# A change to a kernel

A Trainium2 kernel in Tile for eight cores. Each change is traced through the code before it is run; then its result is given, and at the end why.

## The inputs

From the reference program:

~~~python
kernel_name = 'mk_perceiver_d1_seqx_r4_138c11'
~~~

The reference program's inputs, by name, type and shape, before any split over the cores:

~~~text
x: bfloat16 [32, 64, 256]
ctx_1024: bfloat16 [32, 1601, 256]
L0_xattn_Wq: bfloat16 [256, 256]
L0_xattn_bq: bfloat16 [256]
L0_xattn_Wk: bfloat16 [256, 256]
L0_xattn_bk: bfloat16 [256]
L0_xattn_Wv: bfloat16 [256, 256]
L0_xattn_bv: bfloat16 [256]
L0_xattn_Wp: bfloat16 [256, 256]
L0_xattn_bp: bfloat16 [256]
L0_attn_attn_circuit_params: bfloat16 [16, 16]
L0_attn_ffn_circuit_params: bfloat16 [16]
L0_attn_w1: bfloat16 [1024, 16]
L0_attn_b1: bfloat16 [1024]
L0_attn_w2: bfloat16 [256, 1024]
L0_attn_b2: bfloat16 [256]
L0_attn_gamma1: bfloat16 [256]
L0_attn_beta1: bfloat16 [256]
L0_attn_gamma2: bfloat16 [256]
L0_attn_beta2: bfloat16 [256]
L0_ffn_sg: bfloat16 [704, 256]
L0_ffn_su: bfloat16 [704, 256]
L0_ffn_sd: bfloat16 [256, 704]
L0_ffn_rg: bfloat16 [7, 704, 256]
L0_ffn_ru: bfloat16 [7, 704, 256]
L0_ffn_rd: bfloat16 [7, 256, 704]
L0_ffn_wr: bfloat16 [7, 256]
L0_ffn_rb: bfloat16 [7]
~~~

## The kernel

This version passes the check below.

~~~python
import collections
import math
import ml_dtypes
import numpy as np
import concourse.bass as bass
from concourse import mybir
FP = mybir.dt.float32
BF = mybir.dt.bfloat16
HF = mybir.dt.float16
I32 = mybir.dt.int32
U32 = mybir.dt.uint32
AF = mybir.ActivationFunctionType
OP = mybir.AluOpType
AX = mybir.AxisListType
PSUM = bass.MemoryType.PSUM
NB = 4
NK = 1601
NKF = NB * NK
D = 256
E = 8
I = 704
EPS = 1e-5
MAGIC = 12582912.0
SIN_SCALE = -6.2831845
SIN_BIAS = 1.570796
INV_2PI = 1.0 / (2 * math.pi)
Z_LO = 1e-30
Z_HI = 1e30
SHARD = ("core_a", "core_b", "hbm")
def input_shard_spec():
    return {"x": (SHARD, None, None), "ctx_1024": (SHARD, None, None)}
def key_tiles():
    tiles = []
    for b in range(NB):
        for t in range(13):
            tiles.append((b, t, b * NK + t * 128, 128 if t < 12 else NK - 12 * 128))
    return tiles
def kernel(tc, ins, outs):
    nc = tc.nc
    x = ins["x"]
    ctx = ins["ctx_1024"]
    out = outs[0]
    Wq, Wk, Wv, Wp = (ins["L0_xattn_W" + c] for c in "qkvp")
    bq, bv, bp = (ins["L0_xattn_b" + c] for c in "qvp")
    eye = np.eye(128)
    mask4 = 4.0 * (np.arange(128)[:, None] // 16 == np.arange(8)[None, :])
    cb_np = eye.astype(ml_dtypes.bfloat16)
    ch_np = np.concatenate([eye, mask4], axis=1).astype(np.float16)
    cf_np = np.concatenate([eye, np.tile(np.arange(8)[None], (128, 1))], axis=1).astype(np.float32)
    ch_d = nc.inline_tensor(ch_np, name="const_hf")
    cb_d = nc.inline_tensor(cb_np, name="const_bf")
    cf_d = nc.inline_tensor(cf_np, name="const_fp")
    import contextlib
    with contextlib.ExitStack() as st:
        con = st.enter_context(tc.tile_pool(name="con", bufs=1))
        wk = st.enter_context(tc.tile_pool(name="wk", bufs=2))
        pp_s = st.enter_context(tc.tile_pool(name="pps", bufs=5, space=PSUM))
        pp_u = st.enter_context(tc.tile_pool(name="ppu", bufs=1, space=PSUM))
        pp = st.enter_context(tc.tile_pool(name="pp", bufs=2, space=PSUM))
        def PJ(dt=FP, n=512):
            return pp.tile([128, n], dt, tag="pj", name="pj")
        manual = {mybir.EngineType.PE, mybir.EngineType.Activation, mybir.EngineType.DVE, mybir.EngineType.Pool}
        st.enter_context(tc.manual_schedule(engines=manual))
        xt = con.tile([128, 2, D], BF, name="xt")
        nc.sync.dma_start(out=xt[:], in_=x[:, :, :].flatten().rearrange("(t p d) -> p t d", t=2, p=128))
        cb = con.tile([128, 128], BF, name="cb")
        nc.scalar.dma_start(out=cb[:], in_=cb_d[:, :])
        def load_sq(t, w, eng):
            eng.dma_start(out=t, in_=w[:, :].rearrange("(k p) c -> p k c", p=128))
            return t
        def new_PT():
            return wk.tile([128, 512], BF, name="PT", bufs=12)
        stage = [new_PT()[:].rearrange("p (k c) -> p k c", k=2) for _ in range(4)]
        Wk_s = load_sq(stage[0], Wk, nc.scalar)
        chc = con.tile([128, 136], HF, name="chc")
        nc.scalar.dma_start(out=chc[:], in_=ch_d[:, :])
        ident = cb[:, 0:128]
        identh = chc[:, 0:128]
        mask4c = chc[:, 128:136]
        def load_T(name, w):
            r, c = w.shape
            t = con.tile([128, c // 128, r], BF, name=name)
            nc.sync.dma_start_transpose(out=t[:], in_=w[:, :])
            return t
        bq_c = con.tile([128, 2], BF, name="bq_c")
        nc.scalar.dma_start(out=bq_c[:], in_=bq[:].rearrange("(k p) -> p k", p=128), allow_slow_non_contiguous=True)
        ctxf = ctx[:, :, :].flatten().rearrange("(n d) -> n d", d=D)
        ctxT = [wk.tile([128, 2, 1616], BF, name="ctxT", bufs=4) for b in range(NB)]
        coff = [0, 0, 0, 15]
        def load_ctx(b, lo, hi):
            r0 = b * NK - coff[b]
            nc.sync.dma_start_transpose(out=ctxT[b][:, :, lo:hi], in_=ctxf[r0 + lo : r0 + hi, :])
        load_ctx(0, 0, 400)
        Wq_s = load_sq(stage[1], Wq, nc.sync)
        Wv_s = load_sq(stage[2], Wv, nc.sync)
        load_ctx(0, 400, 1616)
        for b in range(1, NB):
            load_ctx(b, 0, 1616)
        Vp = con.tile([128, 52, 16, 17], HF, name="Vp")
        nc.vector.memset(Vp[:, :, :, 16:17], 1.0)
        halfpi = con.tile([128, 1], FP, name="halfpi")
        nc.gpsimd.memset(halfpi[:], SIN_BIAS)
        neghalf = con.tile([128, 1], FP, name="neghalf")
        nc.gpsimd.memset(neghalf[:], -0.5)
        ones_r = con.tile([1, 128], BF, name="ones_r")
        nc.gpsimd.memset(ones_r[:], 1.0)
        w2T = load_T("w2T", ins["L0_attn_w2"])
        GU = [con.tile([128, 2, 2 * I], BF, name=f"GU{e}") for e in range(6)]
        for e in range(2):
            t = wk.tile([128, 2, 1616], BF, name="ctxT", bufs=4)
            GU.append(t[:].rearrange("p k n -> p (k n)")[:, 0 : 4 * I].rearrange("p (k n) -> p k n", k=2))
        DT = con.tile([128, 6, E * D], BF, name="DT")
        rd = ins["L0_ffn_rd"][:, :, :].rearrange("e h i -> (e h) i")
        def load_down(e, f):
            nc.sync.dma_start_transpose(out=DT[:, 0:5, e * D : f * D], in_=rd[(e - 1) * D : (f - 1) * D, 0:640])
            nc.sync.dma_start_transpose(out=DT[:, 5:6, e * D : f * D], in_=rd[(e - 1) * D : (f - 1) * D, 576:704])
        for e in range(E):
            g = ins["L0_ffn_sg"][:, :] if e == 0 else ins["L0_ffn_rg"][e - 1]
            u = ins["L0_ffn_su"][:, :] if e == 0 else ins["L0_ffn_ru"][e - 1]
            nc.sync.dma_start_transpose(out=GU[e][:, :, 0:704], in_=g)
            nc.sync.dma_start_transpose(out=GU[e][:, :, 704:768], in_=u[640:704, :])
            nc.sync.dma_start_transpose(out=GU[e][:, :, 768:1408], in_=u[0:640, :])
            if e == 0:
                nc.sync.dma_start_transpose(out=DT[:, 0:5, 0:D], in_=ins["L0_ffn_sd"][:, 0:640])
                nc.sync.dma_start_transpose(out=DT[:, 5:6, 0:D], in_=ins["L0_ffn_sd"][:, 576:704])
            if e in (1, 4):
                load_down(e, 4 if e == 1 else 8)
        def transpose_to(dst, src, idn, eng, dt):
            ps = PJ(dt, 512 if dt == FP else 1024)
            k, m = src.shape
            nc.tensor.transpose(ps[:m, :k], src, idn[:k, :k])
            eng(dst, ps[:m, :k])
        vcopy = lambda o, i: nc.vector.tensor_copy(o, i)
        acopy = lambda o, i: nc.scalar.copy(o, i)
        def ln_stats(src, cycles=False):
            s6 = wk.tile([128, 6], FP, name="s6")
            nc.vector.bn_stats(out=s6[:], in_=src)
            mv = wk.tile([128, 2], FP, name="mv")
            nc.vector.bn_aggr(out=mv[:], in_=s6[:])
            ve = wk.tile([128, 1], FP, name="ve")
            nc.vector.tensor_scalar(
                out=ve[:], in0=mv[:, 1:2], scalar1=EPS, scalar2=4 * math.pi**2 if cycles else 1.0, op0=OP.add, op1=OP.mult
            )
            rs = wk.tile([128, 1], FP, name="rs")
            nc.gpsimd.tensor_tensor(out=rs[:], in0=ve[:], in1=neghalf[:], op=OP.pow)
            return mv, rs
        def normalize(dst, src, mv, rs):
            nc.vector.tensor_scalar(out=dst, in0=src, scalar1=mv[:, 0:1], scalar2=rs[:], op0=OP.subtract, op1=OP.mult)
        def square_T(name, src, eng):
            t = con.tile([128, 2, D], BF, name=name)
            ps = PJ(BF, 1024)
            for k in range(2):
                for ro in range(2):
                    nc.tensor.transpose(
                        ps[:, k * D + ro * 128 : k * D + (ro + 1) * 128], src[:, ro, k * 128 : (k + 1) * 128], ident
                    )
            eng(t[:].rearrange("p k r -> p (k r)"), ps[:, 0 : 2 * D])
            return t
        xnT = con.tile([128, 2, 256], HF, name="xnT")
        qT = con.tile([128, 2, 256], HF, name="qT")
        bq_f = con.tile([128, 2], FP, name="bq_f")
        Qbd = [con.tile([128, 2, 512], HF, name=f"Qbd{b}") for b in range(NB)]
        xs_ = [ln_stats(xt[:, tt, :]) for tt in range(2)]
        WkT = square_T("WkT", Wk_s, vcopy)
        WqT = square_T("WqT", Wq_s, acopy)
        def q_norm(tt):
            xn = wk.tile([128, D], HF, name="xn", bufs=1)
            normalize(xn[:], xt[:, tt, :], *xs_[tt])
            ps = PJ(HF, 1024)
            for k in range(2):
                nc.tensor.transpose(ps[:, k * 128 : (k + 1) * 128], xn[:, k * 128 : (k + 1) * 128], identh)
            nc.vector.tensor_copy(
                xnT[:, :, tt * 128 : (tt + 1) * 128], ps[:, 0:256].rearrange("p (k t) -> p k t", k=2)
            )
        def q_proj(tt, dc):
            ps = PJ()
            tk = slice(tt * 128, (tt + 1) * 128)
            for k in range(2):
                nc.tensor.matmul(
                    ps[:, 0:128], lhsT=WqT[:, k, dc * 128 : (dc + 1) * 128], rhs=xnT[:, k, tk],
                    start=k == 0, stop=k == 1,
                )
            if tt == 0:
                nc.vector.scalar_tensor_tensor(
                    out=Qbd[0][:, dc, :].rearrange("p (h q) -> p h q", h=8),
                    in0=ps[:, 0:64].unsqueeze(1).to_broadcast([128, 8, 64]), scalar=bq_f[:, dc : dc + 1],
                    in1=mask4c.unsqueeze(2).to_broadcast([128, 8, 64]), op0=OP.add, op1=OP.mult,
                )
            nc.vector.tensor_scalar(
                out=qT[:, dc, tk], in0=ps[:, 0:128], scalar1=bq_f[:, dc : dc + 1], scalar2=None, op0=OP.add
            )
        def q_blocks(b):
            for dc in range(2):
                nc.gpsimd.tensor_tensor(
                    out=Qbd[b][:, dc, :].rearrange("p (h q) -> p h q", h=8),
                    in0=qT[:, dc, b * 64 : (b + 1) * 64].unsqueeze(1).to_broadcast([128, 8, 64]),
                    in1=mask4c.unsqueeze(2).to_broadcast([128, 8, 64]),
                    op=OP.mult,
                )
        kT = con.tile([128, 2, NKF + 64], HF, name="kT")
        nc.gpsimd.memset(kT[:, :, NKF:], 0.0)
        tiles = key_tiles()
        Zall = con.tile([128, NB, 8], FP, name="Zall")
        x1 = con.tile([128, 2, D], FP, name="x1")
        OTs = {}
        Os = {}
        KC = [(0, 400), (400, 800), (800, 1200), (1200, 1601)]
        todo = []
        for b in range(NB):
            for c in range(4):
                for dc in range(2):
                    todo.append((b * NK + KC[c][0] + dc, 0, 4 * b + c, dc))
        for i in range(0, 52, 2):
            todo.append((tiles[i][2], 1, i, 0))
        todo = collections.deque(sorted(todo))
        def proj_k(j, dc):
            b = j // 4
            lo, hi = KC[j % 4]
            o = coff[b]
            ps = PJ()
            for k in range(2):
                nc.tensor.matmul(
                    ps[:, 0 : hi - lo], lhsT=WkT[:, k, dc * 128 : (dc + 1) * 128],
                    rhs=ctxT[b][:, k, o + lo : o + hi], start=k == 0, stop=k == 1,
                )
            nc.vector.tensor_copy(kT[:, dc, b * NK + lo : b * NK + hi], ps[:, 0 : hi - lo])
        def proj_v(i, _):
            ps = PJ()
            for u in (i, i + 1):
                bb, _, off, m = tiles[u]
                off += coff[bb] - bb * NK
                for k in range(2):
                    nc.tensor.matmul(
                        ps[0:m, (u - i) * D : (u - i + 1) * D], lhsT=ctxT[bb][:, k, off : off + m], rhs=WvT[:, k, :],
                        start=k == 0, stop=k == 1,
                    )
            ms = [tiles[u][3] for u in (i, i + 1)]
            if ms[0] == ms[1]:
                nc.vector.tensor_copy(
                    Vp[0 : ms[0], i : i + 2, :, 0:16],
                    ps[0 : ms[0], 0 : 2 * D].rearrange("p (u h d) -> p u h d", u=2, h=16),
                )
            else:
                for u in range(2):
                    nc.vector.tensor_copy(
                        Vp[0 : ms[u], i + u, :, 0:16],
                        ps[0 : ms[u], u * D : (u + 1) * D].rearrange("p (h d) -> p h d", h=16),
                    )
        def project_one():
            if todo:
                _, kind, j, dc = todo.popleft()
                (proj_v if kind else proj_k)(j, dc)
        def project_until(key):
            while todo and todo[0][0] < key:
                project_one()
        background = collections.deque()
        def advance():
            while background:
                try:
                    return next(background[0])
                except StopIteration:
                    background.popleft()
            return None
        def pv_tile(PTs, u, U, i):
            b, t, off, m = tiles[i]
            for r in range(4):
                for dc in range(2):
                    hp = dc * 4 + r
                    c = (u * 2 + dc) * 128
                    nc.tensor.matmul(
                        U[:, hp * 34 : (hp + 1) * 34],
                        lhsT=PTs[r][0:m, c : c + 128],
                        rhs=Vp[0:m, i, 2 * hp : 2 * hp + 2, :].rearrange("p h d -> p (h d)"),
                        start=(t == 0 and r == 0 and dc == 0),
                        stop=t == 12,
                        skip_group_check=True,
                    )
        def attention(after_batch):
            U = None
            extra = 0
            queue = collections.deque()
            def pv_all():
                nonlocal U
                while queue:
                    i, u, PTs = queue.popleft()
                    b, t = tiles[i][0:2]
                    if t == 0:
                        U = pp_u.tile([128, 512], FP, name="U")
                    pv_tile(PTs, u, U, i)
                    if t == 12:
                        normalise_heads(b, U)
                        after_batch(b)
                        break
            for n in range(26):
                S = [pp_s.tile([128, 512], FP, name="S") for _ in range(4)]
                for u in range(2):
                    b, t, off, m = tiles[2 * n + u]
                    for dc in range(2):
                        c = (u * 2 + dc) * 128
                        for r in range(4):
                            rows = slice(32 * r, 32 * r + 32)
                            nc.tensor.matmul(
                                S[r][:, c : c + 128], lhsT=kT[rows, dc, off : off + 128],
                                rhs=Qbd[b][rows, dc, r * 128 : (r + 1) * 128], start=True, stop=True,
                            )
                PTs = [new_PT() for _ in range(4)]
                for r in range(4):
                    nc.scalar.activation(PTs[r][:], S[r][:], AF.Exp)
                key = off + m
                ahead = min(448, 256 + 32 * n) + extra
                project_until(key + 130)
                if todo and todo[0][0] < key + ahead:
                    project_one()
                pv_all()
                queue.append((2 * n, 0, PTs))
                queue.append((2 * n + 1, 1, PTs))
                for _ in range(2):
                    if todo and todo[0][0] < key + ahead:
                        project_one()
                for _ in range(3):
                    if advance() == "sin":
                        extra += 256
                        project_until(key + 384 + extra)
                        break
            while queue:
                pv_all()
        project_one()
        todo.remove(next(x for x in todo if x[1] == 0))
        proj_k(0, 1)
        q_norm(0)
        nc.vector.tensor_copy(bq_f[:], bq_c[:])
        q_proj(0, 0)
        q_proj(0, 1)
        WvT = square_T("WvT", Wv_s, acopy)
        q_norm(1)
        q_proj(1, 0)
        q_proj(1, 1)
        q_blocks(1)
        project_until(300)
        def row(name, v):
            t = con.tile([1, v.shape[0]], BF, name=name)
            nc.gpsimd.dma_start(out=t[:], in_=v[:].rearrange("(o n) -> o n", o=1))
            return t
        def bcast(name, v):
            t = con.tile([128, D], BF, name=name)
            nc.gpsimd.dma_start(out=t[:], in_=v[:].rearrange("(o n) -> o n", o=1).to_broadcast([128, D]))
            return t
        Wp_s = load_sq(stage[3], Wp, nc.gpsimd)
        bv_r = row("bv_r", bv)
        bp_r = row("bp_r", bp)
        w1_s = con.tile([128, 8, 16], BF, name="w1_s")
        nc.gpsimd.dma_start(out=w1_s[:], in_=ins["L0_attn_w1"][:, :].rearrange("(k p) c -> p k c", p=128))
        w1T = con.tile([17, 8, 128], BF, name="w1T")
        nc.gpsimd.dma_start(out=w1T[16:17, :, :], in_=ins["L0_attn_b1"][:].rearrange("(o k p) -> o k p", o=1, p=128))
        wr_s = con.tile([8, D], BF, name="wr_s")
        nc.gpsimd.dma_start(out=wr_s[0:7, :], in_=ins["L0_ffn_wr"][:, :])
        cf = con.tile([128, 136], FP, name="cf")
        nc.gpsimd.dma_start(out=cf[:], in_=cf_d[:, :])
        identf = cf[:, 0:128]
        iota = cf[:, 128:136]
        g1 = bcast("g1", ins["L0_attn_gamma1"])
        b1 = bcast("b1", ins["L0_attn_beta1"])
        g2 = bcast("g2", ins["L0_attn_gamma2"])
        b2 = bcast("b2", ins["L0_attn_beta2"])
        fb2_r = row("fb2_r", ins["L0_attn_b2"])
        rb_r = row("rb_r", ins["L0_ffn_rb"])
        WpT2 = con.tile([128, 2, D], BF, name="WpT2")
        Wpp = con.tile([128, 2, 2, 128], BF, name="Wpp")
        bvp = con.tile([1, 2, 128], BF, name="bvp")
        for k in range(2):
            nc.gpsimd.tensor_copy(
                Wpp[:, k].rearrange("p g (hp d) -> p g hp d", hp=8),
                Wp_s[:, k, :].rearrange("p (hp g d) -> p g hp d", hp=8, g=2),
            )
        nc.gpsimd.tensor_copy(
            bvp[:].rearrange("p g (hp d) -> p g hp d", hp=8), bv_r[:].rearrange("p (hp g d) -> p g hp d", hp=8, g=2)
        )
        wrT = con.tile([128, 2, 8], FP, name="wrT")
        br = con.tile([1, D], HF, name="br")
        def small_weights():
            for g in range(2):
                ps = PJ(BF, 1024)
                for ro in range(2):
                    nc.tensor.transpose(ps[:, ro * 128 : (ro + 1) * 128], Wpp[:, ro, g, :], ident)
                nc.vector.tensor_copy(WpT2[:, g, :], ps[:, 0:256])
                yield
            ps = PJ(BF, 1024)
            for k in range(8):
                nc.tensor.transpose(ps[0:16, k * 128 : (k + 1) * 128], w1_s[:, k, :], ident)
            yield
            nc.vector.tensor_copy(w1T[0:16].rearrange("p k f -> p (k f)"), ps[0:16, :])
            ps = PJ(BF, 1024)
            for k in range(2):
                nc.tensor.transpose(ps[:, k * 8 : k * 8 + 7], wr_s[0:7, k * 128 : (k + 1) * 128], ident[0:7, 0:7])
            nc.vector.tensor_copy(wrT[:, :, 0:7], ps[:, 0:16].rearrange("p (k e) -> p k e", k=2)[:, :, 0:7])
            ps = PJ()
            for g in range(2):
                nc.tensor.matmul(ps[:, g : g + 1], lhsT=bvp[:, g, :], rhs=ones_r[:, 0:1], start=True, stop=True)
            yield
            bv2 = con.tile([128, 2], BF, name="bv2")
            nc.vector.tensor_copy(bv2[:], ps[:, 0:2])
            yield
            ps = PJ()
            for g in range(2):
                nc.tensor.matmul(ps[0:1, 0:D], lhsT=bv2[:, g : g + 1], rhs=WpT2[:, g, :], start=g == 0, stop=g == 1)
            nc.vector.tensor_add(br[:], ps[0:1, 0:D], bp_r[:])
        def row_max_shift(b):
            dg = wk.tile([128, 8, 128], BF, name="dg", bufs=1)
            mx = wk.tile([128, 8, 4], FP, name="mx", bufs=1)
            nm = wk.tile([128, 8], BF, name="nm", bufs=1)
            for hp in range(8):
                for c in range(4):
                    a = b * NK + c * 512
                    e = min(a + 512, (b + 1) * NK)
                    ps = PJ()
                    nc.tensor.matmul(
                        ps[:, 0 : e - a], lhsT=Qbd[b][:, hp // 4, (hp % 4) * 128 : (hp % 4 + 1) * 128],
                        rhs=kT[:, hp // 4, a:e], start=True, stop=True,
                    )
                    nc.vector.reduce_max(out=mx[:, hp, c : c + 1], in_=ps[:, 0 : e - a], axis=AX.X)
            m1 = wk.tile([128, 8], FP, name="m1", bufs=1)
            nc.vector.reduce_max(out=m1[:], in_=mx[:], axis=AX.X)
            nc.vector.tensor_scalar(out=nm[:], in0=m1[:], scalar1=-1.0, scalar2=None, op0=OP.mult)
            for hp in range(8):
                nc.vector.tensor_scalar(out=dg[:, hp, :], in0=ident, scalar1=nm[:, hp : hp + 1], scalar2=None, op0=OP.mult)
            return dg
        def normalise_heads(b, U):
            Uv = U[:, 0:272].rearrange("p (hp g d) -> p hp g d", hp=8, g=2)
            O = wk.tile([128, 8, 16], HF, name="O")
            rz = wk.tile([128, 8], FP, name="rz")
            for g in range(2):
                s = slice(64 * g, 64 * g + 64)
                nc.vector.tensor_copy(Zall[s, b, :], Uv[s, :, g, 16])
            nc.vector.reciprocal(out=rz[:], in_=Zall[:, b, :])
            for g in range(2):
                s = slice(64 * g, 64 * g + 64)
                nc.vector.tensor_tensor(
                    out=O[s], in0=Uv[s, :, g, 0:16], in1=rz[s, :].unsqueeze(2).to_broadcast([64, 8, 16]), op=OP.mult
                )
            Os[b] = O
        def transpose_heads(b):
            OTs[b] = wk.tile([128, 128], HF, name="OT", bufs=3)
            transpose_to(OTs[b][:], Os[b][:].rearrange("p h d -> p (h d)"), identh, vcopy, HF)
            yield
        cpad = con.tile([128, 16, 17], FP, name="cpad")
        dpad = con.tile([128, 16, 17], FP, name="dpad")
        nc.gpsimd.memset(cpad[:, :, 0:1], 0.0)
        nc.gpsimd.memset(dpad[:], 0.0)
        nc.gpsimd.memset(dpad[:, :, 0:1], 1.0)
        g1c = con.tile([128, 16], FP, name="g1c")
        b1c = con.tile([128, 16], FP, name="b1c")
        nc.gpsimd.tensor_scalar(out=g1c[:], in0=g1[:, 0:16], scalar1=INV_2PI, scalar2=None, op0=OP.mult)
        nc.gpsimd.tensor_scalar(out=b1c[:], in0=b1[:, 0:16], scalar1=INV_2PI, scalar2=None, op0=OP.mult)
        h2T = con.tile([128, 2, 256], HF, name="h2T")
        Wt = con.tile([128, 2, 8], FP, name="Wt")
        def stt(out, in0, scalar, in1, op0, op1):
            nc.vector.scalar_tensor_tensor(out=out, in0=in0, scalar=scalar, in1=in1, op0=op0, op1=op1)
        def mid(tt):
            T = lambda name, n=D, dt=FP: wk.tile([128, n], dt, name=name, bufs=1)
            ps = PJ()
            for bb in range(2):
                b = 2 * tt + bb
                po = slice(64 * bb, 64 * bb + 64)
                nc.tensor.matmul(
                    ps[po, 0:D], lhsT=ident[:, po], rhs=xt[:, tt, :], start=True, stop=False
                )
                nc.tensor.matmul(ps[po, 0:D], lhsT=ones_r[:, 0:64], rhs=br[:], start=False, stop=False)
                for g in range(2):
                    nc.tensor.matmul(
                        ps[po, 0:D], lhsT=OTs[b][:, g * 64 : (g + 1) * 64], rhs=WpT2[:, g, :], start=False, stop=g == 1
                    )
            yield
            xx = x1[:, tt, :]
            if tt == 0:
                nc.vector.tensor_copy(xx, ps[:, 0:D])
                src = xx
            else:
                src = ps[:, 0:D]
            mv, rs = ln_stats(src, cycles=True)
            yield
            h = T("h")
            normalize(h[:], src, mv, rs)
            m = T("m")
            nc.vector.tensor_scalar(out=m[:], in0=h[:], scalar1=0.25, scalar2=MAGIC, op0=OP.add, op1=OP.add)
            stt(m[:], m[:], MAGIC, h[:], OP.subtract, OP.subtract)
            nc.scalar.activation(
                cpad[:, :, 1:17], m[:].rearrange("p (g d) -> p g d", g=16), AF.Sin, bias=halfpi[:], scale=SIN_SCALE
            )
            yield
            if tt == 1:
                nc.vector.tensor_copy(xx, src)
            nc.gpsimd.tensor_add(xx, xx, b2[:])
            yield "sin"
            cum = wk.tile([128, 16, 17], FP, name="cum", bufs=1)
            nc.vector.tensor_tensor_scan(
                out=cum[:].rearrange("p g d -> p (g d)"), data0=cpad[:].rearrange("p g d -> p (g d)"),
                data1=dpad[:].rearrange("p g d -> p (g d)"), initial=0.0, op0=OP.mult, op1=OP.add,
            )
            hv = h[:].rearrange("p (g d) -> p g d", g=16)
            stt(hv, hv, 2 * math.pi, cum[:, :, 1:17], OP.mult, OP.add)
            mv, rs = ln_stats(h[:])
            yield
            ya = wk.tile([128, 16], FP, name="ya")
            stt(ya[:], h[:, 0:16], mv[:, 0:1], g1c[:], OP.subtract, OP.mult)
            stt(ya[:], ya[:], rs[:], b1c[:], OP.mult, OP.add)
            wa = wk.tile([128, 16], FP, name="wa")
            nc.vector.tensor_scalar(out=wa[:], in0=ya[:], scalar1=0.25, scalar2=MAGIC, op0=OP.add, op1=OP.add)
            stt(wa[:], wa[:], MAGIC, ya[:], OP.subtract, OP.subtract)
            nc.scalar.activation(wa[:], wa[:], AF.Sin, bias=halfpi[:], scale=SIN_SCALE)
            y1 = T("y1")
            stt(y1[:], h[:], mv[:, 0:1], g1[:], OP.subtract, OP.mult)
            stt(y1[:], y1[:], rs[:], b1[:], OP.mult, OP.add)
            yield "sin"
            qf = wk.tile([128, 17], HF, name="qf")
            nc.gpsimd.memset(qf[:, 16:17], 1.0)
            nc.vector.tensor_tensor_scan(
                out=qf[:, 0:16], data0=wa[:], data1=dpad[:, 0, 1:17], initial=1.0, op0=OP.mult, op1=OP.add
            )
            yield
            qb = wk.tile([17, 128], HF, name="qb")
            transpose_to(qb[:], qf[:], identh, vcopy, HF)
            yield
            r = wk.tile([128, 8, 128], HF, name="r", bufs=1)
            phs = []
            for hf in range(2):
                phs.append(PJ())
                for k in range(4):
                    nc.tensor.matmul(
                        phs[hf][:, k * 128 : (k + 1) * 128], lhsT=w1T[:, hf * 4 + k, :], rhs=qb[:], start=True, stop=True
                    )
            rr = r[:].rearrange("p (f k) t -> p f (k t)", f=2)
            nc.vector.tensor_scalar(out=rr[:, 0], in0=phs[0][:], scalar1=0.0, scalar2=None, op0=OP.max)
            nc.scalar.activation(rr[:, 1], phs[1][:], AF.Relu)
            yield
            pf = PJ()
            nc.tensor.matmul(pf[:, 0:D], lhsT=ones_r[:], rhs=fb2_r[:], start=True, stop=False)
            for k in range(8):
                nc.tensor.matmul(pf[:, 0:D], lhsT=r[:, k, :], rhs=w2T[:, k, :], start=False, stop=k == 7)
            yield
            nc.vector.tensor_tensor(out=y1[:], in0=pf[:, 0:D], in1=y1[:], op=OP.add)
            mv, rs = ln_stats(y1[:])
            yield
            stt(y1[:], y1[:], mv[:, 0:1], g2[:], OP.subtract, OP.mult)
            stt(x1[:, tt, :], y1[:], rs[:], xx, OP.mult, OP.add)
            mv, rs = ln_stats(x1[:, tt, :])
            yield
            h2 = T("m")
            normalize(h2[:], x1[:, tt, :], mv, rs)
            yield
            pt = PJ()
            for k in range(2):
                nc.tensor.transpose(pt[:, k * 128 : (k + 1) * 128], h2[:, k * 128 : (k + 1) * 128], identf)
            pv_ = pt[:, 0:256].rearrange("p (k t) -> p k t", k=2)
            nc.vector.tensor_copy(h2T[:, :, tt * 128 : (tt + 1) * 128], pv_)
            h2Tf = wk.tile([128, 2, 128], FP, name="h2Tf", bufs=1)
            nc.vector.tensor_copy(h2Tf[:], pv_)
            yield
            pl = PJ()
            for k in range(2):
                nc.tensor.matmul(pl[:, 0:7], lhsT=h2Tf[:, k, :], rhs=wrT[:, k, 0:7], start=k == 0, stop=False)
            nc.tensor.matmul(pl[:, 0:7], lhsT=ones_r[:], rhs=rb_r[:], start=False, stop=True)
            yield
            L = wk.tile([128, 8], FP, name="L")
            nc.gpsimd.memset(L[:, 7:8], -3e38)
            nc.vector.tensor_copy(L[:, 0:7], pl[:, 0:7])
            m8 = wk.tile([128, 8], FP, name="m8")
            i8 = wk.tile([128, 8], U32, name="i8")
            nc.vector.max_with_indices(m8[:], i8[:], L[:])
            i8f = wk.tile([128, 2], FP, name="i8f")
            nc.vector.tensor_copy(i8f[:], i8[:, 0:2])
            df = wk.tile([128, 1], FP, name="df")
            nc.vector.tensor_tensor(out=df[:], in0=m8[:, 0:1], in1=m8[:, 1:2], op=OP.subtract)
            th = wk.tile([128, 1], FP, name="th")
            nc.scalar.activation(th[:], df[:], AF.Tanh, scale=0.5)
            yield
            ww = wk.tile([128, 2], FP, name="ww")
            nc.vector.tensor_scalar(out=ww[:, 0:1], in0=th[:], scalar1=0.5, scalar2=0.5, op0=OP.mult, op1=OP.add)
            nc.vector.tensor_scalar(out=ww[:, 1:2], in0=th[:], scalar1=-0.5, scalar2=0.5, op0=OP.mult, op1=OP.add)
            oh = wk.tile([128, 8], FP, name="oh")
            nc.vector.tensor_scalar(out=oh[:], in0=iota, scalar1=i8f[:, 0:1], scalar2=ww[:, 0:1], op0=OP.is_equal, op1=OP.mult)
            nc.vector.tensor_scalar(out=Wt[:, tt, :], in0=iota, scalar1=i8f[:, 1:2], scalar2=ww[:, 1:2], op0=OP.is_equal, op1=OP.mult)
            nc.vector.tensor_add(Wt[:, tt, :], Wt[:, tt, :], oh[:])
        sg = [con.tile([128, 768], BF, name=f"sg{i}") for i in range(2)]
        for t in sg:
            nc.gpsimd.memset(t[0:64, 640:768], 0.0)
        nmoe = [0]
        def moe(tt):
            acc = x1[:, tt, :]
            xs = h2T[:, :, tt * 128 : (tt + 1) * 128]
            def up(e, dst, c):
                for k in range(2):
                    nc.tensor.matmul(
                        dst, lhsT=GU[e][:, k, c * 128 : (c + 1) * 128], rhs=xs[:, k, :], start=k == 0, stop=k == 1
                    )
            def down(e, a):
                y = pp_u.tile([128, 512], FP, name="U")
                for c in range(6):
                    nc.tensor.matmul(
                        y[:, 0:D], lhsT=a[:, c, :], rhs=DT[:, c, e * D : (e + 1) * D], start=c == 0, stop=c == 5
                    )
                return y
            def combine(e, y):
                if e == 0:
                    nc.vector.tensor_tensor(out=acc, in0=y[:, 0:D], in1=acc, op=OP.add)
                else:
                    stt(acc if e < 7 else mine[:, tt, :], y[:, 0:D], Wt[:, tt, e - 1 : e], acc, OP.mult, OP.add)
            prev = y = None
            for e in range(E):
                A, B = [pp_s.tile([128, 512], FP, name="S") for _ in range(2)]
                up(e, B[:, 256:384], 5)
                up(e, B[:, 0:128], 4)
                up(e, B[:, 128:256], 10)
                for c in range(4):
                    up(e, A[:, c * 128 : (c + 1) * 128], c)
                s = sg[nmoe[0] % 2]
                nmoe[0] += 1
                nc.scalar.activation(s[64:128, 640:768], B[0:64, 256:384], AF.Silu)
                nc.scalar.activation(s[:, 512:640], B[:, 0:128], AF.Silu)
                nc.scalar.activation(s[:, 0:512], A[:], AF.Silu)
                if y is not None:
                    combine(e - 2, y)
                yield
                P2 = pp_s.tile([128, 512], FP, name="S")
                for c in range(4):
                    up(e, P2[:, c * 128 : (c + 1) * 128], 6 + c)
                yield
                if prev is not None:
                    y = down(e - 1, prev)
                a = wk.tile([128, 6, 128], BF, name="a")
                av = a[:].rearrange("p k t -> p (k t)")
                nc.vector.tensor_tensor(out=av[:, 0:512], in0=P2[:], in1=s[:, 0:512], op=OP.mult)
                nc.vector.tensor_tensor(out=av[:, 512:768], in0=B[:, 128:384], in1=s[:, 512:768], op=OP.mult)
                prev = a
                yield
            combine(6, y)
            combine(7, down(7, prev))
        mine = con.tile([128, 2, D], BF, name="mine")
        every = con.tile([128, 2, 8, D], BF, name="every")
        def gather(tt):
            with tc.collective(replica_groups=[list(range(8))], shared_outs=[every[:, tt]], sems=1) as cc:
                (recv,) = cc.sems
                cc.remote_dma_broadcast_einops(every[:, tt], mine[:, tt, :], remote_sem=recv, repeat="R p f -> S p R f")
                cc.wait_inc(recv, 16, acquire=[every[:, tt]])
            ov = out[:, :, :].flatten().rearrange("(r t p d) -> t p r d", r=8, t=2, p=128)
            nc.sync.dma_start(out=ov[tt], in_=every[:, tt])
        def after(b):
            background.append(transpose_heads(b))
            if b == 0:
                background.append(small_weights())
            if b % 2 == 1:
                background.append(mid(b // 2))
        q_blocks(2)
        q_blocks(3)
        attention(after)
        filler = moe(0)
        while background:
            advance()
            next(filler, None)
        for _ in filler:
            pass
        gather(0)
        for _ in moe(1):
            pass
        gather(1)
~~~

## The check

Each version is built for the chip and then run in the instruction-level simulator with its race detector on. The run must end, and the outputs must be finite and agree with the reference within bounds. A version can fail by a data race, a semaphore race, a deadlock, NaN or inf, wrong values, a read of memory that it has not written, or a refusal by the build. The simulator fills memory that was never written with NaN and refuses most reads of bytes that still belong to an earlier tile. Tile gives a tile its slot at its first write; tiles of one tag take their slots in the order in which the code first writes them, while other ready work may be reordered; a deadlock over slots is found when the kernel is built.

## Change 1, to the kernel above

~~~diff
--- before.py
+++ after.py
@@ -311,17 +311,17 @@
                 project_until(key + 130)
                 if todo and todo[0][0] < key + ahead:
                     project_one()
+                sin = advance() == "sin"
                 pv_all()
                 queue.append((2 * n, 0, PTs))
                 queue.append((2 * n + 1, 1, PTs))
                 for _ in range(2):
                     if todo and todo[0][0] < key + ahead:
                         project_one()
-                for _ in range(3):
-                    if advance() == "sin":
-                        extra += 256
-                        project_until(key + 384 + extra)
-                        break
+                sin = sin or advance() == "sin"
+                if sin:
+                    extra += 256
+                    project_until(key + 384 + extra)
             while queue:
                 pv_all()
         project_one()
@@ -382,8 +382,8 @@
                 ps = PJ(BF, 1024)
                 for ro in range(2):
                     nc.tensor.transpose(ps[:, ro * 128 : (ro + 1) * 128], Wpp[:, ro, g, :], ident)
+                yield
                 nc.vector.tensor_copy(WpT2[:, g, :], ps[:, 0:256])
-                yield
             ps = PJ(BF, 1024)
             for k in range(8):
                 nc.tensor.transpose(ps[0:16, k * 128 : (k + 1) * 128], w1_s[:, k, :], ident)
@@ -392,6 +392,7 @@
             ps = PJ(BF, 1024)
             for k in range(2):
                 nc.tensor.transpose(ps[:, k * 8 : k * 8 + 7], wr_s[0:7, k * 128 : (k + 1) * 128], ident[0:7, 0:7])
+            yield
             nc.vector.tensor_copy(wrT[:, :, 0:7], ps[:, 0:16].rearrange("p (k e) -> p k e", k=2)[:, :, 0:7])
             ps = PJ()
             for g in range(2):
@@ -403,6 +404,7 @@
             ps = PJ()
             for g in range(2):
                 nc.tensor.matmul(ps[0:1, 0:D], lhsT=bv2[:, g : g + 1], rhs=WpT2[:, g, :], start=g == 0, stop=g == 1)
+            yield
             nc.vector.tensor_add(br[:], ps[0:1, 0:D], bp_r[:])
         def row_max_shift(b):
             dg = wk.tile([128, 8, 128], BF, name="dg", bufs=1)
@@ -440,7 +442,10 @@
             Os[b] = O
         def transpose_heads(b):
             OTs[b] = wk.tile([128, 128], HF, name="OT", bufs=3)
-            transpose_to(OTs[b][:], Os[b][:].rearrange("p h d -> p (h d)"), identh, vcopy, HF)
+            ps = PJ(HF, 1024)
+            nc.tensor.transpose(ps[:, 0:128], Os[b][:].rearrange("p h d -> p (h d)"), identh)
+            yield
+            nc.vector.tensor_copy(OTs[b][:], ps[:, 0:128])
             yield
         cpad = con.tile([128, 16, 17], FP, name="cpad")
         dpad = con.tile([128, 16, 17], FP, name="dpad")
@@ -483,6 +488,7 @@
             m = T("m")
             nc.vector.tensor_scalar(out=m[:], in0=h[:], scalar1=0.25, scalar2=MAGIC, op0=OP.add, op1=OP.add)
             stt(m[:], m[:], MAGIC, h[:], OP.subtract, OP.subtract)
+            yield
             nc.scalar.activation(
                 cpad[:, :, 1:17], m[:].rearrange("p (g d) -> p g d", g=16), AF.Sin, bias=halfpi[:], scale=SIN_SCALE
             )
@@ -506,6 +512,7 @@
             wa = wk.tile([128, 16], FP, name="wa")
             nc.vector.tensor_scalar(out=wa[:], in0=ya[:], scalar1=0.25, scalar2=MAGIC, op0=OP.add, op1=OP.add)
             stt(wa[:], wa[:], MAGIC, ya[:], OP.subtract, OP.subtract)
+            yield
             nc.scalar.activation(wa[:], wa[:], AF.Sin, bias=halfpi[:], scale=SIN_SCALE)
             y1 = T("y1")
             stt(y1[:], h[:], mv[:, 0:1], g1[:], OP.subtract, OP.mult)
@@ -518,7 +525,10 @@
             )
             yield
             qb = wk.tile([17, 128], HF, name="qb")
-            transpose_to(qb[:], qf[:], identh, vcopy, HF)
+            ps = PJ(HF, 1024)
+            nc.tensor.transpose(ps[0:17, 0:128], qf[:], identh)
+            yield
+            nc.vector.tensor_copy(qb[:], ps[0:17, 0:128])
             yield
             r = wk.tile([128, 8, 128], HF, name="r", bufs=1)
             phs = []
@@ -528,9 +538,13 @@
                     nc.tensor.matmul(
                         phs[hf][:, k * 128 : (k + 1) * 128], lhsT=w1T[:, hf * 4 + k, :], rhs=qb[:], start=True, stop=True
                     )
+            yield
             rr = r[:].rearrange("p (f k) t -> p f (k t)", f=2)
             nc.vector.tensor_scalar(out=rr[:, 0], in0=phs[0][:], scalar1=0.0, scalar2=None, op0=OP.max)
-            nc.scalar.activation(rr[:, 1], phs[1][:], AF.Relu)
+            if tt == 0:
+                nc.vector.tensor_scalar(out=rr[:, 1], in0=phs[1][:], scalar1=0.0, scalar2=None, op0=OP.max)
+            else:
+                nc.scalar.activation(rr[:, 1], phs[1][:], AF.Relu)
             yield
             pf = PJ()
             nc.tensor.matmul(pf[:, 0:D], lhsT=ones_r[:], rhs=fb2_r[:], start=True, stop=False)
@@ -550,6 +564,7 @@
             pt = PJ()
             for k in range(2):
                 nc.tensor.transpose(pt[:, k * 128 : (k + 1) * 128], h2[:, k * 128 : (k + 1) * 128], identf)
+            yield
             pv_ = pt[:, 0:256].rearrange("p (k t) -> p k t", k=2)
             nc.vector.tensor_copy(h2T[:, :, tt * 128 : (tt + 1) * 128], pv_)
             h2Tf = wk.tile([128, 2, 128], FP, name="h2Tf", bufs=1)
@@ -571,6 +586,7 @@
             df = wk.tile([128, 1], FP, name="df")
             nc.vector.tensor_tensor(out=df[:], in0=m8[:, 0:1], in1=m8[:, 1:2], op=OP.subtract)
             th = wk.tile([128, 1], FP, name="th")
+            yield
             nc.scalar.activation(th[:], df[:], AF.Tanh, scale=0.5)
             yield
             ww = wk.tile([128, 2], FP, name="ww")
~~~

### Trace

1. The diff, in order:
   - Attention loop: up to three `advance()` calls after the projections become one before `pv_all()` and at most one at the end of the trip; `extra` and `project_until` stay tied to "sin".
   - `small_weights`: the `yield` moves between transposes and the `WpT2` copy; new yields come before the `wrT` copy and before the `br` add. Each holds one "pj" bank.
   - `transpose_heads`: transpose, yield, copy. One "pj" bank is held.
   - `mid`: yields before both Sin activations and before Tanh (SBUF only); after the `qb` transpose (one "pj" bank); after the `phs` matmuls (two "pj" tiles); after the `pt` transposes (one bank).
   - `rr[:, 1]` for tt 0 moves from ScalarE to VectorE.

2. New operands. `nc.vector.tensor_scalar(out=rr[:, 1], in0=phs[1][:], scalar1=0.0, ..., op0=OP.max)` reads one PSUM tensor and writes SBUF fp16, as `rr[:, 0]` does; the Trainium skill's PSUM page lets VectorE read PSUM and take one tensor input from it. `ps = PJ(HF, 1024)` is 2048 bytes, one bank. The `qb` transpose writes 17 partitions by 128 columns, and the copy reads exactly `ps[0:17, 0:128]`. Banks: 5 (S) + 1 (U) + 2 (pj) = 8, unchanged.

3. Is the order of producers kept, for example `OTs[b]` before `mid`? `background` is a queue, and `advance` steps only `background[0]`, popping it at StopIteration. `transpose_heads(1)` therefore ends before `mid(0)` begins, and `small_weights` ends (`br`, `w1T`, `wrT`) before both. No read moves ahead of its write.

4. Which new yields hold "pj" tiles? The pool is `tc.tile_pool(name="pp", bufs=2, space=PSUM)`. With one tile held, a projection taking one `PJ()` at a time still has the other slot, and its VectorE copy comes directly after its matmuls. So the single holds (`transpose_heads`, `WpT2`, `wrT`, `br`, `qb`, `pt`) leave one slot circulating from the free pool. The `phs` yield differs: `phs.append(PJ())` runs twice, both tiles are written by matmul, and then the generator suspends. Zero slots are left. Does any `PJ()` get written before `mid` resumes?

5. Trip numbers for `background`. Batch 0 ends at tile 12, queued at n=6 and popped at n=7, where `after(0)` runs inside `pv_all`, after the first advance. Yields of `transpose_heads(0)`: 2. Yields of `small_weights`: 7 (g0, g1, w1, wr, bvp, bv2, br).
   - n=7: one step. n=8: the second, then g0. n=9: g1, w1. n=10: wr, bvp. n=11: bv2, br.
   - n=12: the generator ends; empty.
   - Batch 1 ends at tile 25, queued at n=12 and popped at n=13. The end advance of n=13 takes the first yield of `transpose_heads(1)`.

6. `mid(0)` yields in order: M1 projection, M2 stats, M3 new, M4 after Sin, M5 "sin", M6 stats, M7 new, M8 "sin", M9 `qf`, M10 `qb` transpose, M11 `qb` copy, M12 `phs` matmuls, M13 `rr`.
   - n=14: `transpose_heads(1)` second yield, M1. n=15: M2, M3. n=16: M4, M5, so `extra` = 256. n=17: M6, M7.
   - n=18: M8 is "sin" on the first advance, so `sin or advance()` skips the second; `extra` = 512.
   - n=19: M9, M10. n=20: M11, M12.

   Trip 20 thus ends with both `phs` tiles written and unread. The next advance is in trip 21, after that trip's `project_until` and first `project_one`.

7. Is `todo` empty by then? Batch 3 starts at 4803. Its last keys are V46 = 4803+896 = 5699, V48 = 5955, K = 6003 and 6004, V50 = 4803+1408 = 6211.
   - n=18: tile 37 has off = 3202+1408 = 4610, key = 4738. The `ahead` in force is 448+256 = 704, bound 5442; then `project_until(4738+384+512 = 5634)`. All five remain.
   - n=19: tile 39, key = 4803+128 = 4931, ahead 960, bound 5891. The first `project_one` takes V46; V48 is beyond it.
   - n=20: tile 41, off = 5059, key = 5187, bound 6147. V48 goes first; the later two are K 6003 and 6004. V50 (6211) is beyond. Then comes M12.
   - n=21: tile 43, off = 5315, key = 5443. `project_until(5573)` does nothing. The bound is 5443+960 = 6403 > 6211, so `project_one` calls `proj_v(50)`, which calls `PJ()` and writes it by matmul.

8. Can that third "pj" tile get a slot? Each `phs` slot frees only after its reader: `tensor_scalar(out=rr[:, 0], in0=phs[0][:]...)` and, for tt 0, the new `rr[:, 1]` one, both on `nc.vector`. They are issued when the advance resumes, after `proj_v(50)` has issued its `Vp` copies on `nc.vector`. `tc.manual_schedule(engines=manual)` names PE and DVE, so their code order is read as fixed, and the Trainium skill's PSUM page calls VectorE's queue strict FIFO. The cycle: V50 matmul waits for a `phs` release; the release waits for `rr`; `rr` stands behind V50's copy on DVE; that copy waits for V50's matmul.

9. Could an earlier copy free a slot? The `qb` tile is copied out at M11 and the n=20 projections' copies precede the `phs` matmuls, so those are already spent in giving `phs` its two slots. In the old code `rr` followed the `phs` matmuls with no yield between, which is why two tiles sufficed. Moving the `rr[:, 1]` reader to DVE puts it behind the same copy.

10. Remaining places: in `mid(1)` the same yield comes with `todo` already empty, and `moe` draws from "S" and "U" only, so it closes. The Sin and Tanh splits only delay SBUF readers whose inputs are written earlier.

11. Weighing: nothing found gives wrong values or stale reads. The one fault is the double hold of "pj" across trip 20 to 21, set by fixed Python arithmetic rather than by timing. The forecast is a slot deadlock found when the kernel is built; the doubt left is in how far `manual_schedule` pins DVE order, and in the step counts.

Verdict before the run: it deadlocks (chance of passing: 6 in 100).

### Result

The version deadlocked.

~~~text
concourse.bass_interp.DeadlockException: Deadlock detected!
Tile pj_1655 (needed by I-1656, InstMatmult from kernel.py::233) is waiting for a slot of tag 'pj' (without tag= or offset=, a tile's tag is its name) of pool 'pp' (bufs=2); all of that tag's slots are held by pj_1617, pj_1622.
If the tiles on a line above must be live at the same time, raise bufs= for their tag or give some of them another tag.
Core 0, ins I-1657, InstMatmult from kernel.py::233 deadlocked waiting for instruction I-1656, InstMatmult from kernel.py::233 to start in instruction I-1657
Core 0, ins I-1658, InstMatmult from kernel.py::233 deadlocked waiting for instruction I-1657, InstMatmult from kernel.py::233 to start in instruction I-1658
Core 0, ins I-1660, InstTensorCopy from kernel.py::245 deadlocked waiting for instruction I-1657, InstMatmult from kernel.py::233 to complete in instruction I-1660
Core 0, ins I-1660, InstTensorCopy from kernel.py::245 deadlocked waiting for instruction I-1659, InstMatmult from kernel.py::233 to complete in instruction I-1660
Core 0, ins I-1661, InstTensorCopy from kernel.py::245 deadlocked waiting for instruction I-1660, InstTensorCopy from kernel.py::245 to start in instruction I-1661
Core 0, ins I-1662, InstTensorScalarPtr from kernel.py::543 deadlocked waiting for instruction I-1
~~~

## Trying a fix

Steps 7 and 8 found it: `pj_1617` and `pj_1622` fit the `phs` pair, and I-1656, writing `pj_1655`, opens `proj_v(50)`. Its copies I-1660 and I-1661 precede `rr` reader I-1662, where the message is cut. Each half needs draining before the next `PJ()`.

~~~diff
--- before.py
+++ after.py
@@ -532,18 +532,16 @@
             yield
             r = wk.tile([128, 8, 128], HF, name="r", bufs=1)
-            phs = []
+            rr = r[:].rearrange("p (f k) t -> p f (k t)", f=2)
             for hf in range(2):
-                phs.append(PJ())
+                ph = PJ()
                 for k in range(4):
                     nc.tensor.matmul(
-                        phs[hf][:, k * 128 : (k + 1) * 128], lhsT=w1T[:, hf * 4 + k, :], rhs=qb[:], start=True, stop=True
-                    )
-            yield
-            rr = r[:].rearrange("p (f k) t -> p f (k t)", f=2)
-            nc.vector.tensor_scalar(out=rr[:, 0], in0=phs[0][:], scalar1=0.0, scalar2=None, op0=OP.max)
-            if tt == 0:
-                nc.vector.tensor_scalar(out=rr[:, 1], in0=phs[1][:], scalar1=0.0, scalar2=None, op0=OP.max)
-            else:
-                nc.scalar.activation(rr[:, 1], phs[1][:], AF.Relu)
+                        ph[:, k * 128 : (k + 1) * 128], lhsT=w1T[:, hf * 4 + k, :], rhs=qb[:], start=True, stop=True
+                    )
+                yield
+                if hf == 0 or tt == 0:
+                    nc.vector.tensor_scalar(out=rr[:, hf], in0=ph[:], scalar1=0.0, scalar2=None, op0=OP.max)
+                else:
+                    nc.scalar.activation(rr[:, hf], ph[:], AF.Relu)
             yield
             pf = PJ()
~~~

Each suspension now holds one "pj" tile, so `proj_v(50)` in trip 21 takes the other slot. The extra yield leaves `mid(0)` two advances after attention: the Tanh one, then the one that writes `Wt`. By then `h2T` and `x1` are written, and `moe(0)` first reads `Wt` in `combine(1)`, at e=3. The remaining printed yields hold at most one tile. A hidden second fault is the remaining risk, and it looks small. Chance of passing: 90 in 100.

The patched version passed the check.

The run confirms that draining one half before the next `PJ()` ends the deadlock, and that no second fault was hidden; it was not run on a chip. The patch cures the fault and keeps every other line of the change. It gives up issuing both halves' matmuls together and adds one suspension to each `mid`. The try's "Each half needs draining before the next `PJ()`" is stricter than the rule: the first kernel fills both halves and drains them before any other `PJ()`, and that passes as well. No other printed suspension carries two "pj" tiles, so none needs mending. The count of two advances after attention agrees with the code.

## Why change 1 failed

The rule: with `bufs=2` for tag 'pj', a third tile waits for a slot while both are held, as the message prints, and a release comes only after the tile's last access, here its last reader. A suspension that holds both slots is therefore safe if nothing issued before the resume first-writes that tag. If something does, one held tile must still be able to lose its last reader without waiting for the new tile. Here neither could: the change put both `rr` readers of `mid(0)` on `nc.vector`, behind the `Vp` copies of `proj_v(50)`, which wait for that tile's matmuls. The first kernel also filled both tiles, but both readers followed without a `yield`, so no projection could come between.

On a chip. The build stops while the instructions are being ordered, so no program exists and nothing reaches a chip.

The trace in hindsight. Steps 6 to 8 decided it and hold on recounting, down to M12 at the end of trip 20 and the bound 6403 against V50's 6211. Step 1's "SBUF only" and step 10's "only delay SBUF readers" are false for `mid(1)`: there `src = ps[:, 0:D]`, so the yield before the first Sin also delays `nc.vector.tensor_copy(xx, src)` and carries one "pj" tile over one more suspension. It does no harm, since `todo` is empty by then and the other slot is free. Step 8's "their code order is read as fixed" leaned on how `manual_schedule` behaves, which the printed code does not show; the deadlock and the waits it printed bear it out and settle the doubt left in step 11.

To carry over. When a `yield` is put between a PSUM tile's writer and its reader, count the tiles of that tag left unread at the suspension against `bufs`. If they fill it, find whether code running before the resume first-writes another tile of that tag and whether every held tile's last reader then waits for that new tile, for example because the new tile's reader is queued ahead of it on the same engine.
